# Rescheduling the transposes, late splits and row statistics of the pipelined attention layer, with earlier placement of the row maxima in the sync queue

A Trainium2 kernel in raw Bass, reviewed for correctness before it was run.

## The reference

~~~python
import numpy as np
import jax
import jax.numpy as jnp
def _softmax(x, axis=-1):
    return jax.nn.softmax(x, axis=axis)
def _gelu(x):
    return jax.nn.gelu(x, approximate=True)
def _silu(x):
    return jax.nn.silu(x)
def _sigmoid(x):
    return jax.nn.sigmoid(x)
def _layernorm(x, axis=-1, eps=1e-05):
    m = jnp.mean(x, axis=axis, keepdims=True)
    v = jnp.var(x, axis=axis, keepdims=True)
    return (x - m) / jnp.sqrt(v + eps)
def _scatter_add(tgt, idx, src, axis=0):
    return tgt.at[idx].add(src)
def _segment_sum(src, seg, n):
    return jax.ops.segment_sum(src, seg, n)
kernel_name = 'mk_cond_seq_d1_seqx_r4_3995c1'
def setup_inputs(seed: int=0):
    np.random.seed(seed)
    _w = jnp.asarray
    def _rec_inputs():
        import jax
        import jax.numpy as jnp
        _rk = jax.random.key(seed)
        x = 7.22e-05 + 1 * jax.random.normal(jax.random.fold_in(_rk, 1), (8, 512, 256), jnp.float32)
        _lenS = 512 - jax.random.randint(jax.random.fold_in(_rk, 7), (8,), 0, max(1, 512 // 4) + 1, jnp.int32)
        _lenS2 = 512 - jax.random.randint(jax.random.fold_in(_rk, 8), (8,), 0, max(1, 512 // 4) + 1, jnp.int32)
        cond_2048 = 0.00386106 + 1.00199 * jax.random.normal(jax.random.fold_in(_rk, 11), (8, 512), jnp.float32)
        _validS = jnp.arange(512)[None, :] < _lenS[:, None]
        _validS2 = jnp.arange(512)[None, :] < _lenS2[:, None]
        _causal = jnp.tril(jnp.ones((512, 512), dtype=bool))
        mask_BxS_ff1 = jnp.where(jnp.ones((8, 512), dtype=bool), 1.0, 0.0).astype(jnp.float32)
        return (x, cond_2048, mask_BxS_ff1)
    x, cond_2048, mask_BxS_ff1 = _rec_inputs()
    def _L0_cond_setup():
        import jax, jax.numpy as jnp
        import numpy as np
        B, T, D, H, TE = (8, 256, 256, 16, 512)
        LN_EPS = 1e-05
        def layer_norm(x, w, b):
            m = jnp.mean(x, axis=-1, keepdims=True)
            v = jnp.var(x, axis=-1, keepdims=True)
            return (x - m) / jnp.sqrt(v + LN_EPS) * w + b
        key = jax.random.key(seed)
        ks = jax.random.split(key, 8)
        s = lambda k, sh: jax.random.normal(k, sh, jnp.float32) * 0.02
        return dict(x=jax.random.normal(ks[0], (B, T, D), jnp.float32), emb=jax.random.normal(ks[1], (B, TE), jnp.float32), src_mask=jnp.ones((B, T), jnp.float32), norm_w=jnp.ones((D,), jnp.float32), norm_b=jnp.zeros((D,), jnp.float32), q_w=s(ks[2], (D, D)), q_b=jnp.zeros((D,), jnp.float32), k_w=s(ks[3], (D, D)), k_b=jnp.zeros((D,), jnp.float32), v_w=s(ks[4], (D, D)), v_b=jnp.zeros((D,), jnp.float32), emb_w=s(ks[5], (TE, 2 * D)), emb_b=jnp.zeros((2 * D,), jnp.float32), sb_norm_w=jnp.ones((D,), jnp.float32), sb_norm_b=jnp.zeros((D,), jnp.float32), out_w=s(ks[6], (D, D)), out_b=jnp.zeros((D,), jnp.float32))
    _L0_cond_all = _L0_cond_setup()
    _L0_cond_in = {k: v for k, v in _L0_cond_all.items() if k in ('norm_w', 'norm_b', 'q_w', 'q_b', 'k_w', 'k_b', 'v_w', 'v_b', 'emb_w', 'emb_b', 'sb_norm_w', 'sb_norm_b', 'out_w', 'out_b')}
    del _L0_cond_all
    return {'x': x, 'cond_2048': cond_2048, 'mask_BxS_ff1': mask_BxS_ff1, 'L0_cond_norm_w': _L0_cond_in['norm_w'], 'L0_cond_norm_b': _L0_cond_in['norm_b'], 'L0_cond_q_w': _L0_cond_in['q_w'], 'L0_cond_q_b': _L0_cond_in['q_b'], 'L0_cond_k_w': _L0_cond_in['k_w'], 'L0_cond_k_b': _L0_cond_in['k_b'], 'L0_cond_v_w': _L0_cond_in['v_w'], 'L0_cond_v_b': _L0_cond_in['v_b'], 'L0_cond_emb_w': _L0_cond_in['emb_w'], 'L0_cond_emb_b': _L0_cond_in['emb_b'], 'L0_cond_sb_norm_w': _L0_cond_in['sb_norm_w'], 'L0_cond_sb_norm_b': _L0_cond_in['sb_norm_b'], 'L0_cond_out_w': _L0_cond_in['out_w'], 'L0_cond_out_b': _L0_cond_in['out_b']}
def reference(x, cond_2048, mask_BxS_ff1, L0_cond_norm_w, L0_cond_norm_b, L0_cond_q_w, L0_cond_q_b, L0_cond_k_w, L0_cond_k_b, L0_cond_v_w, L0_cond_v_b, L0_cond_emb_w, L0_cond_emb_b, L0_cond_sb_norm_w, L0_cond_sb_norm_b, L0_cond_out_w, L0_cond_out_b):
    import jax
    import jax.numpy as jnp
    def _L0_cond_ref(x, emb, src_mask, norm_w, norm_b, q_w, q_b, k_w, k_b, v_w, v_b, emb_w, emb_b, sb_norm_w, sb_norm_b, out_w, out_b):
        import jax, jax.numpy as jnp
        import numpy as np
        B, T, D, H, TE = (8, 256, 256, 16, 512)
        LN_EPS = 1e-05
        def layer_norm(x, w, b):
            m = jnp.mean(x, axis=-1, keepdims=True)
            v = jnp.var(x, axis=-1, keepdims=True)
            return (x - m) / jnp.sqrt(v + LN_EPS) * w + b
        Bx, Tx, Dx = x.shape
        xn = layer_norm(x, norm_w, norm_b)
        q = (xn @ q_w + q_b).reshape(Bx, Tx, H, -1)
        k = (xn @ k_w + k_b).reshape(Bx, Tx, H, -1)
        att = jnp.einsum('bnhl,bmhl->bnmh', q, k)
        mask = src_mask.reshape(Bx, 1, Tx, 1)
        att = att + (1.0 - mask) * -1000000.0
        att = jax.nn.softmax(att, axis=2)
        v = ((xn @ v_w + v_b) * src_mask[:, :, None]).reshape(Bx, Tx, H, -1)
        y = jnp.einsum('bnmh,bmhl->bnhl', att, v).reshape(Bx, Tx, Dx)
        e = jax.nn.silu(emb) @ emb_w + emb_b
        scale, shift = jnp.split(e[:, None, :], 2, axis=2)
        h = layer_norm(y, sb_norm_w, sb_norm_b) * (1.0 + scale) + shift
        h = jax.nn.silu(h) @ out_w + out_b
        return x + h
    x = _L0_cond_ref(x, cond_2048, mask_BxS_ff1, L0_cond_norm_w, L0_cond_norm_b, L0_cond_q_w, L0_cond_q_b, L0_cond_k_w, L0_cond_k_b, L0_cond_v_w, L0_cond_v_b, L0_cond_emb_w, L0_cond_emb_b, L0_cond_sb_norm_w, L0_cond_sb_norm_b, L0_cond_out_w, L0_cond_out_b)
    return x
_drawn_inputs = setup_inputs
def setup_inputs(seed=0):
    import zlib
    import numpy as np
    out = dict(_drawn_inputs(seed))
    spreads = {'L0_cond_norm_w': (1.0, 0.6),
     'L0_cond_norm_b': (0.0, 0.272),
     'L0_cond_q_b': (0.0, 0.8),
     'L0_cond_k_b': (0.0, 2.0),
     'L0_cond_v_b': (0.0, 0.1),
     'L0_cond_emb_b': (0.0, 0.1),
     'L0_cond_sb_norm_w': (1.0, 0.2),
     'L0_cond_sb_norm_b': (0.0, 0.364),
     'L0_cond_out_b': (0.0, 0.1)}
    factors = {'L0_cond_q_w': 2.667}
    for name, (base, spread) in spreads.items():
        noise = np.random.default_rng([zlib.crc32(name.encode()), seed]).standard_normal(out[name].shape)
        drawn = base * np.exp(spread * noise) if base else spread * noise
        out[name] = jnp.asarray(drawn.astype(out[name].dtype))
    for name, factor in factors.items():
        out[name] = (out[name] * factor).astype(out[name].dtype)
    return out
~~~

## The kernel before

This version passed the check below.

Parts that the change does not touch are left out, as marked.

~~~python
from contextlib import ExitStack
import concourse.bass as bass
from concourse import mybir
F32 = mybir.dt.float32
BF16 = mybir.dt.bfloat16
ALU = mybir.AluOpType
ACT = mybir.ActivationFunctionType
AXIS_X = mybir.AxisListType.X
P = 128
B, T, D = 8, 512, 256
HEADS = 16
HD = D // HEADS
TE = 512
EPS = 1e-5
MASKED = 1000000.0
CH = T // P
KD = D // P
KE = TE // P
GH = 4
NG = HEADS // GH
GC = GH * HD
STEPS = NG * CH
UNITS = STEPS * GH
MAX_LEAD = 6
PAIRS = GH // 2
P_SLOTS = 4
ST_BANKS = 2
PARTS = 3
COPIES = PARTS + 1
HALF = P // 2
ROWS_PROD = 3 * HD
ROWS_MX = PARTS + ROWS_PROD
ROW_MAX = ROWS_MX
ROWS_ALL = HALF + ROWS_MX
VW = 32
X_DMAS = 2
WEIGHT_DMAS = 2 * KD + 2 + 2
EMB_DMAS = 6
ROW_DMAS = 10
TWO_ONES = 1.0 + 0x3F80 / 2 ** 23
A, Z, AZ = (0,), (1,), (0, 1)
JOBS = {
    0: ("proj", 3, 0, AZ), 1: ("xturn", 0, 1, AZ), 2: ("xturn", 1, 1, AZ),
    3: ("proj", 0, 1, A), 4: ("proj", 0, 1, Z), 5: ("vproj", 0, 1, A), 6: ("vproj", 0, 1, Z),
    7: ("proj", 1, 1, A), 8: ("proj", 1, 1, Z), 9: ("vproj", 1, 1, A), 10: ("vproj", 1, 1, Z),
    11: ("proj", 2, 1, A), 12: ("proj", 2, 1, Z), 13: ("outp", 0, -1, A), 14: ("outp", 0, -1, Z),
    15: ("outp", 1, -1, AZ),
}
FIRST_JOBS = {1: ("xturn", 0, 1, AZ), 2: ("xturn", 1, 1, AZ), 3: ("proj", 0, 1, AZ), 5: ("vproj", 0, 1, AZ),
              6: ("proj", 1, 1, AZ), 7: ("vproj", 1, 1, AZ), 8: ("proj", 2, 1, AZ)}
SIDE = {1: ("yturn", 3, -1), 6: ("yturn", 0, 0), 7: ("hturn", 0, -1), 9: ("hturn", 1, -1),
        11: ("yturn", 1, 0), 14: ("yturn", 2, 0)}
TURNS = {2: 1, 6: 2, 10: 3, 14: 4}
TURN_OF = {3: 2, 0: 6, 1: 10, 2: 14}
LATE = {(1, 2): ("proj", 3, 0), (6, 0): ("proj", 0, 1), (8, 2): ("hturn", 0, -1), (10, 0): ("proj", 1, 1),
        (11, 0): ("hturn", 1, -1), (14, 0): ("proj", 2, 1)}
LATE_FIRST = {(8, 0): ("proj", 1, 1), (14, 1): ("proj", 2, 1)}
X_STAT = {(11, 2): (0,), (12, 2): (1,), (13, 0): (2,), (13, 2): (3,), (14, 2): (4,)}
Y_STAT = {(3, 0): (0,), (3, 2): (1,), (4, 0): (2,), (4, 2): (3,), (5, 0): (4,)}
X_STAT_FIRST = 5
TURN_STEP = 8
EMBEDDING_STEP = 11
WARM_FIRST = {2: 5, 8: 10}
WARM_MASK = 12
WARM_MAX = 5
WARM_LAST = 18
WARM_TAIL = 5
def work_at(table, b, step):
    if step not in table or not job_exists(table[step][0], b, table[step][2]):
        return None
    kind, i, db = table[step][0:3]
    return (kind, i, b + db) + table[step][3:]
def job_at(b, step):
    if step < 0:
        b, step = b - 1, step + STEPS
    return work_at(FIRST_JOBS if isinstance(b, int) and b == -1 else JOBS, b, step)
def side_at(b, step):
    if step < 0:
        b, step = b - 1, step + STEPS
    return work_at(SIDE, b, step)
def late_at(b, step, place):
    return work_at(LATE_FIRST if isinstance(b, int) and b == -1 else LATE, b, (step, place))
def turn_at(b, step):
    i = TURNS.get(step)
    if i is None or not exists(b + i // NG):
        return None
    return i % NG, b + i // NG
def exists(batch):
    return not isinstance(batch, int) or 0 <= batch < B
def job_exists(kind, b, db):
    if isinstance(b, int) and b == B and kind in ("hturn", "outp"):
        return False
    return exists(b + db)
def wait(engine, semaphore, count):
    if not isinstance(count, int) or count > 0:
        engine.wait_ge(semaphore, count)
def wait_apart(engine, met, semaphore, count):
    if not isinstance(count, int):
        engine.wait_ge(met, 1)
    wait(engine, semaphore, count)
def attention_layer(nc, x, cond, mask, norm_w, norm_b, q_w, q_b, k_w, k_b, v_w, v_b,
                    emb_w, emb_b, sb_w, sb_b, out_w, out_b, out):
    with ExitStack() as ctx:
        def sb(name, shape, dt=F32):
            return ctx.enter_context(nc.sbuf_tensor(name, shape, dt))
        def psum(name, shape, dt=F32):
            return ctx.enter_context(nc.psum_tensor(name, shape, dt))
        def sem(name):
            return ctx.enter_context(nc.semaphore(name))
        w_qk = sb("w_qk", [P, KD, NG, 2 * GC])
        w_v = sb("w_v", [P, KD, D])
        w_o = sb("w_o", [P, KD, D])
        w_e = sb("w_e", [P, KE, 2 * D])
        nw_col = sb("nw_col", [P, KD])
        nb_col = sb("nb_col", [P, KD])
        sbw_col = sb("sbw_col", [P, KD])
        sbb_col = sb("sbb_col", [P, KD])
        eb_col = sb("eb_col", [P, 2 * KD])
        qkb_col = sb("qkb_col", [P, NG])
        vb_row = sb("vb_row", [P, D])
        ob_row = sb("ob_row", [P, D])
        ident = sb("ident", [P, P])
        exponent = sb("exponent", [P, CH])
        cond_in = sb("cond_in", [B, TE])
        cond_tanh = sb("cond_tanh", [B, TE])
        cond_silu = sb("cond_silu", [B, TE])
        cond_t = sb("cond_t", [P, KE, B])
        emb_t = sb("emb_t", [P, 2 * KD, B])
        mod_full = sb("mod_full", [P, 2, KD, B])
        mod_half = sb("mod_half", [P, 2, KD, B])
        mod_now = sb("mod_now", [P, 2, KD])
        mask_in = sb("mask_in", [B, T])
        mask_bias = sb("mask_bias", [B, T])
        mask_rest = sb("mask_rest", [B, 2, T])
        mask_parts = sb("mask_parts", [B, PARTS, T], BF16)
        mask_col = sb("mask_col", [P, CH, B])
        mask_now = sb("mask_now", [P, CH])
        warm_in = sb("warm_in", [P, T], BF16)
# ... lines 139 to 177 left out
        qk_dram = nc.dram_tensor("qk_dram", (NG, COPIES, HD, 2 * GH, T), BF16, kind="Internal").ap()
        mask_dram = nc.dram_tensor("mask_dram", (B, PARTS, T), BF16, kind="Internal").ap()
# ... lines 180 to 214 left out
        pv_done = sem("pv_done")
        turned = {k: sem(f"{k}_done") for k in ("proj", "yturn", "cturn", "xturn", "hturn", "outp", "vproj")}
        max_done = sem("max_done")
        exp_done = sem("exp_done")
# ... lines 219 to 249 left out
        def emptied(kind, i, batch):
            if kind == "proj":
                return part0_ready, NG * batch + i + 1
            if kind == "yturn":
                return y_ready, NG * batch + i + 1
            of = {"xturn": xt_ready, "vproj": v_plain_ready, "hturn": h_lin_ready, "outp": out_ready}[kind]
            return of, 2 * batch + i + 1
        first_ps = {("xturn", 0): job_ps[:, :], ("xturn", 1): mx_ps[0][:, 0, :], ("proj", 0): mx_ps[0][:, 1, :],
                    ("vproj", 0): mx_ps[1][:, 0, :], ("proj", 1): mx_ps[1][:, 1, :], ("vproj", 1): job_ps[:, :],
                    ("proj", 2): st_ps[0][:, :]}
        def job_bank(kind, i, b):
            return first_ps[kind, i] if isinstance(b, int) and b == -1 else job_ps[:, :]
# ... lines 262 to 299 left out
        def _(pe):
            def keep_warm(ps, count):
                for _ in range(count):
                    pe.matmul(ps[:, :], warm_in[:, 0:P], warm_in[:, :], start=True, stop=True)
            pe.wait_ge(warm_ready, 1)
            keep_warm(pv_ps, 8)
# ... lines 306 to 324 left out
            def max_quad(b, t):
# ... lines 326 to 336 left out
                for j in range(PAIRS):
# ... lines 338 to 343 left out
                    for half in range(2):
                        base, h = HALF * half, PAIRS * half + j
                        pe.matmul(mx_ps[j][:, half, :], q_rows[base:base + ROWS_MX, g, h, c * P:(c + 1) * P],
                                  k_rows[base:base + ROWS_MX, g, h, :], start=True, stop=True,
                                  tile_position=(base, 0)).then_inc(max_ready, 1)
            def max_turn(b, t):
# ... lines 350 to 354 left out
            def st_unit(b, t, h):
# ... lines 356 to 365 left out
                pe.matmul(st_ps[u % ST_BANKS][:, :], k_rows[0:ROWS_ALL, g, h, c * P:(c + 1) * P],
                          q_rows[0:ROWS_ALL, g, h, :], start=True, stop=True).then_inc(st_ready, 1)
            def pv_step(b, t):
                b, t = (b, t - 1) if t else (b - 1, STEPS - 1)
# ... lines 370 to 378 left out
                for h in range(GH):
                    mm = pe.matmul(pv_ps[VW * h:VW * (h + 1), :], v_rows[:, c, g * GH + h, :], probs[:, t % P_SLOTS, h, :],
                                   start=(c == 0), stop=(c == CH - 1), tile_position=(0, VW * h), skip_group_check=True)
                mm.then_inc(pv_done, 1)
            def last_rows():
# ... lines 384 to 400 left out
            def job(t, b):
# ... lines 402 to 405 left out
                if freed:
                    wait(pe, *freed)
                if kind == "proj":
                    if isinstance(d, int) and d == 0 and i == 0:
                        pe.wait_ge(weights_loaded, WEIGHT_DMAS * 16)
# ... lines 411 to 433 left out
            def side(t, b):
# ... lines 435 to 447 left out
                pe.wait_ge(max_done, PAIRS * (STEPS * mb + step) + 1)
                if kind == "yturn":
                    pe.wait_ge(yt_ready, NG * d + i + 1)
                    for c in range(CH):
# ... lines 452 to 480 left out
        def _(act):
# ... lines 482 to 492 left out
            def read_job(b, t, half):
# ... lines 494 to 496 left out
                ps = job_bank(kind, i, b if t >= 0 else b - 1)
                if kind == "proj" and half == 1:
                    if isinstance(d, int) and d == 0 and 0 < i < 3:
                        fill_half(i - 1)
# ... lines 501 to 503 left out
                elif half == 1:
                    return
                elif kind == "proj":
                    act.wait_ge(turned["proj"], NG * d + i + 1)
                    wait(act, rest_ready, NG * d + i)
                    act.activation(qk_full[:, :], ps, ACT.Identity, bias=qkb_col[:, i:i + 1])
                elif kind == "xturn":
                    act.wait_ge(turned["xturn"], KD * d + i + 1)
                    wait(act, turned["proj"], NG * d)
                    act.activation(x_norm_t[:, i, :], ps, ACT.Identity, bias=nb_col[:, i:i + 1],
                                   scale=nw_col[:, i:i + 1]).then_inc(xt_ready, 1)
# ... lines 515 to 519 left out
            def read_side(b, t, half):
                if not side_at(b, t) or side_at(b, t)[0] != "hturn":
                    return
                _, i, d = side_at(b, t)
                if half == 0:
                    act.wait_ge(turned["hturn"], KD * d + i + 1)
                    act.wait_ge(mod_ready, d + 1)
                    wait(act, h_ready, KD * d)
# ... lines 528 to 541 left out
            def yt_copy(b, t):
# ... lines 543 to 546 left out
                act.wait_ge(pv_done, STEPS * b + CH * (g + 1))
                wait(act, turned["yturn"], NG * b + g)
                act.copy(y_t[:, :], pv_ps[:, :]).then_inc(yt_ready, 1)
            def body(b):
# ... lines 551 to 578 left out
        def _(dve):
# ... lines 580 to 610 left out
            def embedding():
# ... lines 612 to 621 left out
                dve.tensor_scalar(mod_half[:, :, :, :], mod_full[:, :, :, :], 0.5, None, ALU.mult).then_inc(setup_done, 1)
            def max_pair(b, t, j):
                ahead = t + MAX_LEAD
                mb, step = (b, ahead) if ahead < STEPS else (b + 1, ahead - STEPS)
# ... lines 626 to 631 left out
                by_pair = negmax[:, g % 2, :].rearrange("p (a j c) -> p a j c", a=2, c=CH)
                dve.tensor_reduce(by_pair[:, :, j, c], mx_ps[j][:, :, :], AXIS_X, ALU.max, negate=True).then_inc(max_done, 1)
            def stats(src, raw, c, ready):
                dve.bn_stats(raw[:, c, :], src[:, c, :]).then_inc(ready, 1)
# ... lines 636 to 661 left out
            def read_job(b, t):
                if side_at(b, t) and side_at(b, t)[0] == "yturn":
                    _, i, d = side_at(b, t)
                    by_head = mx_ps[0][:, 0, :].rearrange("p (c h w) -> p c h w", h=GH, w=VW)
                    dve.wait_ge(turned["yturn"], NG * d + i + 1)
                    wait(dve, y_ready, NG * d + i)
                    dve.reciprocal(y_recip[:, :, :], by_head[:, :, :, HD]).then_inc(recip_ready, 1)
# ... lines 669 to 681 left out
            def late_job(b, t, place):
                if not late_at(b, t, place):
                    return
                kind, i, d = late_at(b, t, place)
                if kind == "proj":
                    n = NG * d + i
                    dve.wait_ge(rest_ready, n + 1)
                    wait(dve, copies_saved, 16 * COPIES * n)
                    dve.tensor_copy(qk_parts[:, 1, :], qk_rest[:, :]).then_inc(part1_ready, 1)
                elif kind == "hturn":
                    dve.wait_ge(h_tanh_ready, KD * d + i + 1)
                    wait(dve, turned["outp"], 2 * d)
# ... lines 694 to 696 left out
                if at == 0:
                    dve.wait_ge(x_loaded, X_DMAS * 16 * (d + 1))
                    wait(dve, x_norm_ready, CH * d)
                if at < CH:
                    stats(x_in, x_stats, at, x_bn)
                else:
                    moments(x_stats, x_mv, x_negmean, x_vareps, x_bn, x_stat_ready, d)
            def y_stat(d, at):
                if at == 0:
                    dve.wait_ge(y_ready, NG * (d + 1))
                    wait(dve, y_norm_ready, CH * d)
                if at < CH:
                    stats(y, y_stats, at, y_bn)
                else:
                    moments(y_stats, y_mv, y_negmean, y_vareps, y_bn, y_stat_ready, d)
            def stats_at(b, t, place):
                first = isinstance(b, int) and b == -1
                if exists(b + 2) and not first:
                    for at in X_STAT.get((t, place), ()):
                        x_stat(b + 2, at)
                if first and (t, place) == (X_STAT_FIRST, 0):
                    for at in range(CH + 1):
                        x_stat(1, at)
                if exists(b - 1) and not last_body(b):
                    for at in Y_STAT.get((t, place), ()):
                        y_stat(b - 1, at)
            def last_stats(part):
                dve.wait_ge(y_ready, NG * (B - 1) + NG - 1 + part)
                first, stop = ((0, D - GC), (D - GC, D))[part]
                for c in range(CH):
                    dve.bn_stats(y_last_stats[:, c, part, :], y[:, c, first:stop]).then_inc(y_bn, 1)
            def last_rows():
                done = 2 * CH * (B - 1)
                dve.wait_ge(y_bn, done + 2 * CH)
                dve.memset(spacer[:, :], 0.0)
                for c in range(CH):
                    dve.bn_aggr(y_mv[:, c, :], y_last_stats[:, c, :, :].rearrange("p a s -> p (a s)")).then_inc(y_bn, 1)
                dve.wait_ge(y_bn, done + 3 * CH)
                dve.tensor_scalar(y_negmean[:, :], y_mv[:, :, 0], -1.0, None, ALU.mult)
                dve.tensor_scalar(y_vareps[:, :], y_mv[:, :, 1], EPS, None, ALU.add).then_inc(y_stat_ready, 1)
                dve.wait_ge(y_rstd_ready, B)
                dve.wait_ge(turned["hturn"], KD * (B - 1))
                for half in range(2):
                    c = 2 * half + 1
                    dve.tensor_scalar(y_norm[:, c, :], y[:, c, :], y_negmean[:, c:c + 1], y_rstd[:, c:c + 1],
                                      ALU.add, ALU.mult).then_inc(last_norm[half], 1)
                dve.wait_ge(mod_ready, B)
                dve.wait_ge(turned["outp"], 2 * (B - 1))
                for half in range(2):
                    at = half * 2 * P
                    dve.wait_ge(last_turned, KD * half + KD)
                    for k in (1, 0):
                        if k == 0:
                            dve.wait_ge(last_tanh, KD * half + 1)
                        dve.tensor_scalar(h_lin[:, k, at:at + 2 * P], last_ps[half][k][:, 0:2 * P], mod_now[:, 0, k:k + 1],
                                          mod_now[:, 1, k:k + 1], ALU.mult, ALU.add).then_inc(last_lin, 1)
                    dve.wait_ge(last_tanh, KD * half + KD)
                    dve.wait_ge(last_lin, KD * half + KD)
                    dve.scalar_tensor_tensor(h_t[:, :, at:at + 2 * P], h_tanh[:, :, at:at + 2 * P], 1.0,
                                             h_lin[:, :, at:at + 2 * P], ALU.add, ALU.mult).then_inc(last_h, 1)
                dve.wait_ge(res_ready, B)
                dve.wait_ge(out_saved, 2 * 16 * (B - 1))
                for half in range(2):
                    dve.wait_ge(turned["outp"], 2 * (B - 1) + half + 1)
                    dve.tensor_tensor(out_sb[:, 2 * half:2 * half + 2, :], last_out[half][:, :].rearrange("p (c f) -> p c f", f=D),
                                      x_res[:, 2 * half:2 * half + 2, :], ALU.add).then_inc(out_ready, 1)
            def body(b):
                if isinstance(b, int) and b == -1:
                    for at in range(CH + 1):
                        x_stat(0, at)
                    half_norm(x_in, x_norm, x_negmean, x_rstd, x_rstd_ready, x_norm_ready, 0)
                    mask_rows()
                    first_parts()
                    silu_of_cond()
                    dve.memset(k_rows[0:HALF + P // 4, NG // 2:NG, :, :].bitcast(F32), TWO_ONES).then_inc(k_preset, 1)
                for t in range(STEPS):
                    read_job(b, t - 1)
                    late_job(b, t, 0)
                    stats_at(b, t, 0)
                    split_max(b, t)
                    late_job(b, t, 1)
                    max_pair(b, t, 0)
                    stats_at(b, t, 1)
                    max_pair(b, t, 1)
                    late_job(b, t, 2)
                    stats_at(b, t, 2)
                    if t == 0 and isinstance(b, int) and b == 0:
                        embedding()
                    if t == TURN_STEP - 1 and isinstance(b, int) and b == -1:
                        dve.wait_ge(cond_turned, 1)
                        dve.tensor_copy(cond_t[:, :, :], st_ps[1][:, 0:KE * B].rearrange("p (k b) -> p k b", b=B)).then_inc(cond_ready, 1)
                    if last_body(b) and 0 < t < 3:
                        last_stats(t - 1)
                if last_body(b):
                    last_rows()
            run(dve, body, B - 2)
        @block.gpsimd
        def _(pool):
            pool.memset(ident[:, :], 1.0).then_inc(pool_chain, 1)
            pool.memset(exponent[:, :], -0.5)
            pool.wait_ge(pool_chain, 1)
            pool.affine_select(ident[:, :], ident[:, :], pattern=[[-1, P]], compare_op=ALU.is_equal, fill=0.0,
                               base=0, channel_multiplier=1).then_inc(consts_ready, 1)
            pool.wait_ge(consts_ready, 1)
            def preset_q(first):
                groups, done = slice(first, first + 2), 3 * first // 2
                pool.memset(q_rows[0:HALF + P // 4, groups, :, :].bitcast(F32), 0.0).then_inc(q_preset, 1)
                pool.wait_ge(q_preset, done + 1)
                pool.memset(q_rows[0:P // 4, groups, 0:PAIRS, :].bitcast(F32), TWO_ONES).then_inc(q_preset, 1)
                pool.wait_ge(q_preset, done + 2)
                pool.memset(q_rows[HALF:HALF + P // 4, groups, PAIRS:GH, :].bitcast(F32), TWO_ONES).then_inc(q_preset, 1)
                pool.wait_ge(q_preset, done + 3)
            preset_q(0)
            def presets():
                pool.wait_ge(part2_ready, 1)
                preset_q(NG // 2)
                pool.memset(v_rows[:, :, :, :], 0.0).then_inc(pool_chain, 1)
                pool.wait_ge(pool_chain, 2)
                pool.memset(v_rows[:, :, :, HD:HD + 1], 1.0).then_inc(pool_chain, 1)
                pool.wait_ge(pool_chain, 3)
            def root(vareps, rstd, stat_ready, rstd_ready, d):
                pool.wait_ge(stat_ready, d + 1)
                pool.tensor_tensor(rstd[:, :], vareps[:, :], exponent[:, :], ALU.pow).then_inc(rstd_ready, 1)
            def scale(src, dst, negmean, rstd, rstd_ready, norm_ready, d, chunks):
                wait_apart(pool, consts_ready, rstd_ready, d + 1)
                for c in range(chunks):
                    pool.tensor_scalar(dst[:, c, :], src[:, c, :], negmean[:, c:c + 1], rstd[:, c:c + 1],
                                       ALU.add, ALU.mult).then_inc(norm_ready, 1)
            def last_norms():
                pool.wait_ge(y_stat_ready, B)
                pool.tensor_tensor(y_rstd[:, :], y_vareps[:, :], exponent[:, :], ALU.pow).then_inc(y_rstd_ready, 1)
                pool.wait_ge(y_rstd_ready, B)
                for half in range(2):
                    c = 2 * half
                    pool.tensor_scalar(y_norm[:, c, :], y[:, c, :], y_negmean[:, c:c + 1], y_rstd[:, c:c + 1],
                                       ALU.add, ALU.mult).then_inc(last_norm[half], 1)
            def take_rest(b, i, db):
                if not exists(b + db):
                    return
                n = NG * (b + db) + i
                pool.wait_ge(part0_ready, n + 1)
                wait(pool, part1_ready, n)
                wait(pool, part2_ready, n)
                pool.tensor_tensor(qk_rest[:, :], qk_full[:, :], qk_parts[:, 0, :], ALU.subtract).then_inc(rest_ready, 1)
            def take_part2(b, i, db):
                if not exists(b + db):
                    return
                n = NG * (b + db) + i
                pool.wait_ge(part1_ready, n + 1)
                wait(pool, copies_saved, 16 * COPIES * n)
                pool.tensor_tensor(qk_parts[:, 2, :], qk_rest[:, :], qk_parts[:, 1, :], ALU.subtract).then_inc(part2_ready, 1)
            def values(b, g):
                if not exists(b):
                    return
                n = NG * b + g
                pool.wait_ge(v_plain_ready, 2 * (b + 1))
                wait(pool, v_ready, n)
                pool.tensor_tensor(v_biased[:, :, :], v_plain[:, :, g * GC:(g + 1) * GC],
                                   vb_row[:, g * GC:(g + 1) * GC].unsqueeze(1).broadcast_to((P, CH, GC)),
                                   ALU.add).then_inc(v_biased_ready, 1)
                pool.wait_ge(v_biased_ready, n + 1)
                wait(pool, pv_done, STEPS * (b - 1) + CH * (g + 1))
# ... lines 859 to 865 left out
                scale(x_in, x_norm, x_negmean, x_rstd, x_rstd_ready, x_norm_ready, d, chunks)
            def body(b):
                if isinstance(b, int) and b == -1:
                    x_norms(0, 1)
                    presets()
                take_rest(b, 3, 0)
                take_part2(b, 3, 0)
                values(b, 3)
                if exists(b + 1):
                    if isinstance(b, int) and b == -1:
                        pool.wait_ge(mask_col_ready, 1)
                    wait_apart(pool, consts_ready, v_ready, NG * (b + 1))
                    pool.tensor_copy(mask_now[:, :], mask_col[:, :, bass.ds(b + 1, 1)].rearrange("p c b -> p (c b)")
                                     ).then_inc(now_ready, 1)
                if not (isinstance(b, int) and b == -1):
                    take_rest(b, 0, 1)
                if exists(b - 1) and not last_body(b):
                    wait(pool, turned["hturn"], KD * (b - 1))
                    root(y_vareps, y_rstd, y_stat_ready, y_rstd_ready, b - 1)
                if not (isinstance(b, int) and b == -1):
                    take_part2(b, 0, 1)
                if exists(b - 1):
                    if last_body(b):
                        last_norms()
                    else:
                        scale(y, y_norm, y_negmean, y_rstd, y_rstd_ready, y_norm_ready, b - 1, CH)
                    wait(pool, h_lin_ready, KD * (b - 1))
                    if isinstance(b, int) and b == 1:
                        pool.wait_ge(setup_done, 1)
                    pool.tensor_copy(mod_now[:, :, :], mod_half[:, :, :, bass.ds(b - 1, 1)].rearrange("p a k b -> p a (k b)")
                                     ).then_inc(mod_ready, 1)
                if exists(b - 1):
                    pool.wait_ge(res_loaded, 16 * b)
                    pool.tensor_tensor(x_res[:, :, :], x_res[:, :, :],
                                       ob_row[:, :].unsqueeze(1).broadcast_to((P, CH, D)), ALU.add).then_inc(res_ready, 1)
                take_rest(b, 1, 1)
                take_part2(b, 1, 1)
                if exists(b + 1):
                    pool.wait_ge(now_ready, b + 2)
                values(b + 1, 0)
                values(b + 1, 1)
                take_rest(b, 2, 1)
                take_part2(b, 2, 1)
                values(b + 1, 2)
                if exists(b + 2):
                    x_norms(b + 2, CH)
            run(pool, body, B - 2)
        @block.sync
        def _(sp):
            def load_x(d):
                for c in range(X_DMAS):
                    sp.dma_start(x_in[:, 2 * c:2 * c + 2, :], batch_of(x_dram, d)[:, 2 * c:2 * c + 2, :]).then_inc(x_loaded, 16)
            load_x(0)
            with nc.allow_non_contiguous_dma(reason="small vectors, once"):
                for dst, src in ((nb_col, norm_b), (nw_col, norm_w)):
                    sp.dma_start(dst[:, :], src.rearrange("(k p) -> p k", p=P)).then_inc(norm_loaded, 16)
                sp.dma_start(cond_in[:, :], cond[:, :]).then_inc(cond_loaded, 16)
                sp.dma_start(mask_in[:, :], mask[:, :]).then_inc(mask_loaded, 16)
                loads = [(w_qk[:, k, :, n * GC:(n + 1) * GC], w[k * P:(k + 1) * P, :].rearrange("p (g c) -> p g c", c=GC))
                         for k in range(KD) for n, w in enumerate((q_w, k_w))]
                for n, src in enumerate((q_b, k_b)):
                    loads.append((qkb_col[n * GC:(n + 1) * GC, :], src.rearrange("(g c) -> c g", c=GC)))
                loads.append((w_v[:, :, :], v_w.rearrange("(k p) n -> p k n", p=P)))
                loads.append((vb_row[:, :], v_b.rearrange("(a n) -> a n", a=1).broadcast_to((P, D))))
                assert len(loads) == WEIGHT_DMAS
                for dst, src in loads:
                    sp.dma_start(dst, src).then_inc(weights_loaded, 16)
                loads = [(sbw_col[:, :], sb_w.rearrange("(k p) -> p k", p=P)),
                         (sbb_col[:, :], sb_b.rearrange("(k p) -> p k", p=P)),
                         (eb_col[:, :], emb_b.rearrange("(k p) -> p k", p=P)),
                         (ob_row[:, :], out_b.rearrange("(a n) -> a n", a=1).broadcast_to((P, D))),
                         (w_e[:, :, :], emb_w.rearrange("(k p) n -> p k n", p=P)),
                         (w_o[:, :, :], out_w.rearrange("(k p) n -> p k n", p=P))]
                assert len(loads) == EMB_DMAS
                for dst, src in loads:
                    sp.dma_start(dst, src).then_inc(emb_loaded, 16)
            sp.wait_ge(x_norm_ready, CH)
            load_x(1)
            sp.wait_ge(maskp_ready, 1)
            sp.dma_start(mask_dram[:, :, :], mask_parts[:, :, :]).then_inc(mask_saved, 16)
            def spread(b, i, db, turns_first):
                d, n = b + db, NG * (b + db) + i
                def save(copy, part, ready):
                    sp.wait_ge(ready, n + 1)
                    sp.dma_start(qk_dram[i, copy].rearrange("l h t -> h l t"), qk_parts[:, part, :]
                                 ).then_inc(copies_saved, 16)
                first = isinstance(d, int) and d == 0
                if exists(d):
                    save(0, 0, part0_ready)
                    save(1, 0, part0_ready)
                if turns_first:
                    place_max(b, i)
                if exists(d):
                    save(2, 1, part1_ready)
                    save(3, 2, part2_ready)
                    if first and i == 0:
                        sp.wait_ge(mask_saved, 16)
                        sp.wait_ge(q_preset, 3)
                        sp.wait_ge(k_preset, 1)
                    if first and i == 2:
                        sp.wait_ge(k_preset, 2)
                        sp.wait_ge(q_preset, 6)
                    for half in range(2):
                        sp.dma_start(k_rows[HALF * half:HALF * half + PARTS, i, PAIRS * half:PAIRS * (half + 1), :],
                                     mask_dram[bass.ds(d, 1)].rearrange("a s t -> (a s) t").unsqueeze(1).broadcast_to(
                                         (PARTS, PAIRS, T))).then_inc(rows_filled[i], 16)
                if not turns_first:
                    place_max(b, i)
                if exists(d):
                    sp.wait_ge(copies_saved, 16 * COPIES * (n + 1))
                    for half in range(1 if first and i < 2 else 2):
                        fill_rows(sp, i, half)
            def place_max(b, i):
                if not turn_at(b, TURN_OF[i]):
                    return
                g, d = turn_at(b, TURN_OF[i])
                sp.wait_ge(max_split, NG * d + g + 1)
                for part in range(1 if isinstance(d, int) and d == 0 and g == 0 else 2):
                    sp.dma_start(max_row(g, part), max_parts[:, g % 2, part:part + 1, :]).then_inc(max_filled[g], 16)
            def body(b):
                if exists(b - 1):
                    wait_apart(sp, maskp_ready, out_ready, 2 * (b - 1))
                    sp.dma_start(x_res[:, :, :], batch_of(x_dram, b - 1)).then_inc(res_loaded, 16)
                spread(b, 3, 0, True)
                spread(b, 0, 1, False)
                if exists(b + 2) and not (isinstance(b, int) and b == -1):
                    wait_apart(sp, maskp_ready, x_norm_ready, CH * (b + 2))
                    load_x(b + 2)
                spread(b, 1, 1, False)
                spread(b, 2, 1, isinstance(b, int) and b == -1)
                for i in range(2):
                    if exists(b - 1):
                        wait_apart(sp, maskp_ready, out_ready, 2 * (b - 1) + i + 1)
                        sp.dma_start(batch_of(out_dram, b - 1)[:, 2 * i:2 * i + 2, :], out_sb[:, 2 * i:2 * i + 2, :]
                                     ).then_inc(out_saved, 16)
            run(sp, body, B - 2)
            sp.wait_ge(out_saved, 2 * 16 * B)
_INS = ["x", "cond_2048", "mask_BxS_ff1", "L0_cond_norm_w", "L0_cond_norm_b", "L0_cond_q_w", "L0_cond_q_b",
        "L0_cond_k_w", "L0_cond_k_b", "L0_cond_v_w", "L0_cond_v_b", "L0_cond_emb_w", "L0_cond_emb_b",
        "L0_cond_sb_norm_w", "L0_cond_sb_norm_b", "L0_cond_out_w", "L0_cond_out_b"]
def kernel(**inputs):
    import numpy as _np
    import concourse.bacc as _bacc
    from concourse import mybir as _mybir
    from concourse.bass_utils import run_bass_kernel_spmd as _run
    nc = _bacc.Bacc("TRN2", target_bir_lowering=False, num_devices=1)
    arrays, args = {}, []
    for name in _INS:
        a = _np.ascontiguousarray(inputs[name])
        arrays[f"in_{name}"] = a
        args.append(nc.dram_tensor(f"in_{name}", a.shape, _mybir.dt.from_np(a.dtype), kind="ExternalInput").ap())
    args.append(nc.dram_tensor("out_0", (B, T, D), F32, kind="ExternalOutput").ap())
    attention_layer(nc, *args)
    r = _run(nc, [arrays], core_ids=[0])
    return r.results[0]["out_0"]
~~~

## The change

The change evens out the sixteen-step schedule. Every `yturn` now comes one step after its group's last PV product, and the second `hturn` moves to step 11, with its SiLU product late in step 12 just before `outp`. On the vector engine the first max reduction of a step runs ahead of the late work at place 1, so TensorE gets its max bank back sooner. On the sync queue the row maxima are always sent before the second and third bf16 parts, so the score matmuls of the next group wait less.

~~~diff
--- before.py
+++ after.py
@@ -47,16 +47,16 @@
     15: ("outp", 1, -1, AZ),
 }
 FIRST_JOBS = {1: ("xturn", 0, 1, AZ), 2: ("xturn", 1, 1, AZ), 3: ("proj", 0, 1, AZ), 5: ("vproj", 0, 1, AZ),
               6: ("proj", 1, 1, AZ), 7: ("vproj", 1, 1, AZ), 8: ("proj", 2, 1, AZ)}
-SIDE = {1: ("yturn", 3, -1), 6: ("yturn", 0, 0), 7: ("hturn", 0, -1), 9: ("hturn", 1, -1),
-        11: ("yturn", 1, 0), 14: ("yturn", 2, 0)}
+SIDE = {1: ("yturn", 3, -1), 5: ("yturn", 0, 0), 7: ("hturn", 0, -1), 9: ("yturn", 1, 0),
+        11: ("hturn", 1, -1), 13: ("yturn", 2, 0)}
 TURNS = {2: 1, 6: 2, 10: 3, 14: 4}
 TURN_OF = {3: 2, 0: 6, 1: 10, 2: 14}
-LATE = {(1, 2): ("proj", 3, 0), (6, 0): ("proj", 0, 1), (8, 2): ("hturn", 0, -1), (10, 0): ("proj", 1, 1),
-        (11, 0): ("hturn", 1, -1), (14, 0): ("proj", 2, 1)}
+LATE = {(1, 2): ("proj", 3, 0), (6, 1): ("proj", 0, 1), (8, 2): ("hturn", 0, -1), (10, 1): ("proj", 1, 1),
+        (12, 2): ("hturn", 1, -1), (14, 1): ("proj", 2, 1)}
 LATE_FIRST = {(8, 0): ("proj", 1, 1), (14, 1): ("proj", 2, 1)}
-X_STAT = {(11, 2): (0,), (12, 2): (1,), (13, 0): (2,), (13, 2): (3,), (14, 2): (4,)}
+X_STAT = {(11, 0): (0,), (11, 2): (1,), (12, 0): (2,), (13, 0): (3,), (14, 2): (4,)}
 Y_STAT = {(3, 0): (0,), (3, 2): (1,), (4, 0): (2,), (4, 2): (3,), (5, 0): (4,)}
 X_STAT_FIRST = 5
 TURN_STEP = 8
 EMBEDDING_STEP = 11
@@ -773,10 +773,10 @@
                     read_job(b, t - 1)
                     late_job(b, t, 0)
                     stats_at(b, t, 0)
                     split_max(b, t)
+                    max_pair(b, t, 0)
                     late_job(b, t, 1)
-                    max_pair(b, t, 0)
                     stats_at(b, t, 1)
                     max_pair(b, t, 1)
                     late_job(b, t, 2)
                     stats_at(b, t, 2)
@@ -942,9 +942,9 @@
             sp.wait_ge(x_norm_ready, CH)
             load_x(1)
             sp.wait_ge(maskp_ready, 1)
             sp.dma_start(mask_dram[:, :, :], mask_parts[:, :, :]).then_inc(mask_saved, 16)
-            def spread(b, i, db, turns_first):
+            def spread(b, i, db):
                 d, n = b + db, NG * (b + db) + i
                 def save(copy, part, ready):
                     sp.wait_ge(ready, n + 1)
                     sp.dma_start(qk_dram[i, copy].rearrange("l h t -> h l t"), qk_parts[:, part, :]
@@ -952,10 +952,9 @@
                 first = isinstance(d, int) and d == 0
                 if exists(d):
                     save(0, 0, part0_ready)
                     save(1, 0, part0_ready)
-                if turns_first:
-                    place_max(b, i)
+                place_max(b, i)
                 if exists(d):
                     save(2, 1, part1_ready)
                     save(3, 2, part2_ready)
                     if first and i == 0:
@@ -968,10 +967,8 @@
                     for half in range(2):
                         sp.dma_start(k_rows[HALF * half:HALF * half + PARTS, i, PAIRS * half:PAIRS * (half + 1), :],
                                      mask_dram[bass.ds(d, 1)].rearrange("a s t -> (a s) t").unsqueeze(1).broadcast_to(
                                          (PARTS, PAIRS, T))).then_inc(rows_filled[i], 16)
-                if not turns_first:
-                    place_max(b, i)
                 if exists(d):
                     sp.wait_ge(copies_saved, 16 * COPIES * (n + 1))
                     for half in range(1 if first and i < 2 else 2):
                         fill_rows(sp, i, half)
@@ -985,15 +982,15 @@
             def body(b):
                 if exists(b - 1):
                     wait_apart(sp, maskp_ready, out_ready, 2 * (b - 1))
                     sp.dma_start(x_res[:, :, :], batch_of(x_dram, b - 1)).then_inc(res_loaded, 16)
-                spread(b, 3, 0, True)
-                spread(b, 0, 1, False)
+                spread(b, 3, 0)
+                spread(b, 0, 1)
                 if exists(b + 2) and not (isinstance(b, int) and b == -1):
                     wait_apart(sp, maskp_ready, x_norm_ready, CH * (b + 2))
                     load_x(b + 2)
-                spread(b, 1, 1, False)
-                spread(b, 2, 1, isinstance(b, int) and b == -1)
+                spread(b, 1, 1)
+                spread(b, 2, 1)
                 for i in range(2):
                     if exists(b - 1):
                         wait_apart(sp, maskp_ready, out_ready, 2 * (b - 1) + i + 1)
                         sp.dma_start(batch_of(out_dram, b - 1)[:, 2 * i:2 * i + 2, :], out_sb[:, 2 * i:2 * i + 2, :]
~~~

## The check

The check is the build for the chip, then a run in the instruction-level simulator with its race detector on. The run must end, and the outputs must be finite and agree with the reference within bounds. The ways it can end:

A. it passes
B. a data race: two accesses to the same memory (SBUF, PSUM or DRAM) that nothing orders, a PSUM bank conflict among them
C. a semaphore race: a wait that different increments can meet, or an increment or clear that is not ordered with a wait and can change what the wait sees
D. deadlock or hang: instructions wait on each other for ever, whether the build finds the cycle, the simulator stops, or the run times out
E. NaN or inf turns up in an output or on the way
F. wrong values: finite, but they differ from the reference by more than the check allows
G. a read of memory that was never written or still holds another tile's data, or an access out of bounds
H. the build refuses the kernel: no space, an operand or instruction that the hardware rules do not allow, or a check of the builder such as low-precision accumulation
I. the chip stops the program with an error

## The review, before the run

The five engines run separate in-order streams joined only by semaphores (the Trainium skill, "Trainium Architecture — The Big Picture"). Moving table entries therefore mainly risks a cycle of waits, or a lost ordering on a single-buffered tensor.

**Least trusted: buffer `y`, DVE against Pool.** `y` has no batch slot. DVE fills one group's columns of batch b in `read_job` for a `yturn`. Pool reads batch b-1 from the same bytes in `scale(y, y_norm, ..., b - 1, CH)`. The write of group 0 of batch b must follow that read. The wait itself is in lines not shown, most likely on `y_norm_ready` at `CH * d` in `read_job`. The earlier version passed with the race detector on, and nothing else visible orders the two.

Pool's order in body b is:
- `take_rest(b, 0, 1)`
- `root(...)` for b-1
- `take_part2(b, 0, 1)`, which waits `part1_ready` at n + 1 with n = NG*(b+1)
- `scale(y, ...)`

So `scale` cannot start until DVE has done the late `proj 0` split.

Before the change, DVE did that split at (6, 0). It read `yturn 0` (side step 6) through `read_job(b, t - 1)` at the start of step 7. The split came first, so the order was sound.

After the change, `5: ("yturn", 0, 0)` makes DVE read it at the start of step 6. The split is now `(6, 1): ("proj", 0, 1)`, later in that step, after `read_job`, `split_max` and `max_pair(b, t, 0)`.

Numbers at b = 1:
- Pool waits `part1_ready` ≥ 9. The eight earlier increments are batch 0's n = 0, 1, 2, then (1,2), (6,1), (10,1), (14,1) of b = 0, then (1,2) of b = 1. The ninth is (6,1) of b = 1.
- DVE at step 6 must hold its write of batch 1's group 0 until `y_norm_ready` ≥ 4.
- Pool gives those four counts only after the ninth `part1_ready`.

Each waits for the other. Body 0 escapes because no batch precedes it. If the guard sits on TensorE's `yturn` instead, the cycle remains, since DVE first waits `turned["yturn"]`. If there were no guard, it would be a race.

**Sync queue.** `place_max` for step 6, 10 or 14 now waits `max_split` before `save(2, 1, part1_ready)`. DVE runs `split_max` before the place 1 split in those steps, so the orders agree. In body -1 only `spread(b, 2, 1)` has a turn, and it was already placed first. The first iteration keeps its order.

**Max rows.** Rewriting group g's row follows `max_split`. That count follows the max matmuls, which TensorE issues after the previous batch's scores for that group. Safe.

**`max_pair` before late place 1.** In body -1, `(14, 1)` splits group 2, while that step's max uses batch 0 step 4, group 1. There is no dependence.

**`yturn` timing.** Group 3 already ran one step after its last PV (step 1 of the next body). Groups 0 to 2 now match at 5, 9 and 13. Counts stay in order.

**`hturn 1`.** Side 11 and late (12, 2) repeat the offset of side 7 and late (8, 2). `h_ready` comes before `outp` at step 13. `h_lin_ready` and `turned["hturn"]` keep their order.

**x statistics.** Pieces 0 to 4 stay in order. `load_x(b + 2)` follows `spread(b, 0, 1)`, which needs DVE only through step 6, so (11, 0) adds no cycle of its own.

**Job bank and parts.** `proj 1` is read around step 9 and needs `proj 0`'s copies, which need DVE step 6. `proj 2` around step 13 needs DVE step 10. Both fit.

**Numerics, shapes, space.** No arithmetic, shape, dtype or allocation changes.

Chances: A 4%, B 6%, C 1%, D 86%, E 0.5%, F 1%, G 0.5%, H 0.5%, I 0.5%.

Forecast: D

## The result

The version deadlocked.

~~~text
DeadlockException: Deadlock detected!
simulate(): machine quiescent with 12 timeline(s) still parked — deadlock:
  core 0 I-2530: parked on SemWait { wait: SyncWait { sync_type: semaphore, id: 141, ant_name: Some("st_ready"), wait_mode: sem_ge_imm, wait_value: Some(91), wait_reg: None }, receive_overhead_ns: 8 }
  core 0 I-2532: parked on DeviceAcquire { device: Engine { engine: Activation, component: WAIT_STAGE }, role: OTHER, parts: DeviceParts { mask: 65535, mode: 0 } }
  core 0 I-2534: parked on DeviceAcquire { device: Engine { engine: Activation, component: WAIT_STAGE }, role: OTHER, parts: DeviceParts { mask: 65535, mode: 0 } }
  core 0 I-3548: parked on SemWait { wait: SyncWait { sync_type: semaphore, id: 171, ant_name: Some("y_norm_ready"), wait_mode: sem_ge_imm, wait_value: Some(4), wait_reg: None }, receive_overhead_ns: 7 }
  core 0 I-3550: parked on DeviceAcquire { device: Engine { engine: DVE, component: WAIT_STAGE }, role: OTHER, parts: DeviceParts { mask: 65535, mode: 0 } }
  core 0 I-4571: parked on SemWait { wait: SyncWait { sync_type: semaphore, id: 154, ant_name: Some("part1_ready"), wait_mode: sem_ge_imm, wait_value: Some(9), wait_reg: None }, receive_overhead_ns: 8 }
  core 0 I-5065: parked on SemWait { wait: SyncWait { sync_type: semaphore, id: 156, ant_name: Some("max_split"), wait_mode: sem_ge_imm, wait_value: Some(7), wait_reg: None }, receive_overhead_ns: 0 }
  core 0 I-788: parked on DeviceAcquire { device: Engine { engine: PE, component: WAIT_STAGE }, role: OTHER, parts: DeviceParts { mask: 65535, mode: 0 } }
  core 0 I-788: parked on SemWait { wait: SyncWait { sync_type: semaphore, id: 163, ant_name: Some("y_ready"), wait_mode: sem_ge_imm, wait_value: Some(5), wait_reg: None }, receive_overhead_ns: 29 }
  core 0 I-789: parked on DeviceAcquire { device: Engine { engine: PE, component: WAIT_STAGE }, role: OTHER, parts: DeviceParts { mask: 65535, mode: 0 } }
  core 0 I-791: parked on DeviceAcquire { device: Engine { engine: PE, component: WAIT_STAGE }, role: OTHER, parts: DeviceParts { mask: 65535, mode: 0 } }
  Core 0: DVE waits for PL, PL waits for DVE.
  The program has branches, so an instruction said to be still to come may never run.
  Core 0: DVE is stuck at I-3548 (TensorTensor, kernel.py:671): y_norm_ready (Sem171) is 0 and must be >= 4. PL I-4574 (TensorScalarPtr, kernel.py:823) would add 1, but comes 2 instructions after I-4571, where PL is stuck; 15 more instructions would add to it.
[cut]
~~~

## The repair

A later version passed the same check. Against the failing version:

~~~diff
--- before.py
+++ after.py
@@ -50,19 +50,19 @@
               6: ("proj", 1, 1, AZ), 7: ("vproj", 1, 1, AZ), 8: ("proj", 2, 1, AZ)}
 SIDE = {1: ("yturn", 3, -1), 5: ("yturn", 0, 0), 7: ("hturn", 0, -1), 9: ("yturn", 1, 0),
         11: ("hturn", 1, -1), 13: ("yturn", 2, 0)}
 TURNS = {2: 1, 6: 2, 10: 3, 14: 4}
 TURN_OF = {3: 2, 0: 6, 1: 10, 2: 14}
 LATE = {(1, 2): ("proj", 3, 0), (6, 1): ("proj", 0, 1), (8, 2): ("hturn", 0, -1), (10, 1): ("proj", 1, 1),
         (12, 2): ("hturn", 1, -1), (14, 1): ("proj", 2, 1)}
 LATE_FIRST = {(8, 0): ("proj", 1, 1), (14, 1): ("proj", 2, 1)}
 X_STAT = {(11, 0): (0,), (11, 2): (1,), (12, 0): (2,), (13, 0): (3,), (14, 2): (4,)}
-Y_STAT = {(3, 0): (0,), (3, 2): (1,), (4, 0): (2,), (4, 2): (3,), (5, 0): (4,)}
+Y_STAT = {(2, 2): (0,), (3, 0): (1,), (3, 2): (2,), (4, 0): (3, 4)}
 X_STAT_FIRST = 5
 TURN_STEP = 8
 EMBEDDING_STEP = 11
 WARM_FIRST = {2: 5, 8: 10}
 WARM_MASK = 12
 WARM_MAX = 5
 WARM_LAST = 18
 WARM_TAIL = 5
 def work_at(table, b, step):
@@ -871,30 +871,29 @@
                 take_rest(b, 3, 0)
                 take_part2(b, 3, 0)
                 values(b, 3)
                 if exists(b + 1):
                     if isinstance(b, int) and b == -1:
                         pool.wait_ge(mask_col_ready, 1)
                     wait_apart(pool, consts_ready, v_ready, NG * (b + 1))
                     pool.tensor_copy(mask_now[:, :], mask_col[:, :, bass.ds(b + 1, 1)].rearrange("p c b -> p (c b)")
                                      ).then_inc(now_ready, 1)
-                if not (isinstance(b, int) and b == -1):
-                    take_rest(b, 0, 1)
-                if exists(b - 1) and not last_body(b):
-                    wait(pool, turned["hturn"], KD * (b - 1))
-                    root(y_vareps, y_rstd, y_stat_ready, y_rstd_ready, b - 1)
-                if not (isinstance(b, int) and b == -1):
-                    take_part2(b, 0, 1)
                 if exists(b - 1):
                     if last_body(b):
                         last_norms()
                     else:
+                        wait(pool, turned["hturn"], KD * (b - 1))
+                        root(y_vareps, y_rstd, y_stat_ready, y_rstd_ready, b - 1)
                         scale(y, y_norm, y_negmean, y_rstd, y_rstd_ready, y_norm_ready, b - 1, CH)
+                if not (isinstance(b, int) and b == -1):
+                    take_rest(b, 0, 1)
+                    take_part2(b, 0, 1)
+                if exists(b - 1):
                     wait(pool, h_lin_ready, KD * (b - 1))
                     if isinstance(b, int) and b == 1:
                         pool.wait_ge(setup_done, 1)
                     pool.tensor_copy(mod_now[:, :, :], mod_half[:, :, :, bass.ds(b - 1, 1)].rearrange("p a k b -> p a (k b)")
                                      ).then_inc(mod_ready, 1)
                 if exists(b - 1):
                     pool.wait_ge(res_loaded, 16 * b)
                     pool.tensor_tensor(x_res[:, :, :], x_res[:, :, :],
                                        ob_row[:, :].unsqueeze(1).broadcast_to((P, CH, D)), ALU.add).then_inc(res_ready, 1)
~~~

## Which parts matter

Each of these was run through the same check:

- only the part of the repair at lines 59 to 59 (from `Y_STAT = {(3, 0): (0,), (3, 2): (1,), (4, 0): (2,), (4, 2): (3,), (5, `) of the failing version: deadlocked, as before
- only the part of the repair at lines 880 to 886 (from `if not (isinstance(b, int) and b == -1):`) of the failing version: deadlocked, as before
- only the part of the repair at lines 891 to 892 (from `scale(y, y_norm, y_negmean, y_rstd, y_rstd_ready, y_norm_ready, b - 1,`) of the failing version: failed with a data race ("RaceCondition: Single-core race (core 0) / WRITE(qk_rest) without proper synchronization with prior op READ(qk_rest) which is Pool instruction #41, but this WRITE is only synchronized with Pool instructions through #40. / Prior Instruction I-4507 :  PL TensorTensor wait:S[copies_saved]>=256 out=[dt.bfloat16@qk_parts_set+1024:[[1536, 128], [1, 512]]] in=[dt.float32@qk_rest_set:[[512, 128], [1, 512]], dt.bfloat16@qk_parts_set+512:[[1536, 128], [1, 512]]] op=AluOpType.subtract  update:S[part2_ready]++1")
- the repair without its part at lines 59 to 59 (from `Y_STAT = {(3, 0): (0,), (3, 2): (1,), (4, 0): (2,), (4, 2): (3,), (5, `) of the failing version: passed the check
- the repair without its part at lines 880 to 886 (from `if not (isinstance(b, int) and b == -1):`) of the failing version: failed with a data race ("RaceCondition: Single-core race (core 0) / WRITE(qk_rest) without proper synchronization with prior op READ(qk_rest) which is Pool instruction #41, but this WRITE is only synchronized with Pool instructions through #40. / Prior Instruction I-4507 :  PL TensorTensor wait:S[copies_saved]>=256 out=[dt.bfloat16@qk_parts_set+1024:[[1536, 128], [1, 512]]] in=[dt.float32@qk_rest_set:[[512, 128], [1, 512]], dt.bfloat16@qk_parts_set+512:[[1536, 128], [1, 512]]] op=AluOpType.subtract  update:S[part2_ready]++1")
- the repair without its part at lines 891 to 892 (from `scale(y, y_norm, y_negmean, y_rstd, y_rstd_ready, y_norm_ready, b - 1,`) of the failing version: deadlocked, as before

## Why

**The cycle.** `y` has one copy, so DVE may write group 0 of batch 1 only after Pool has normalised batch 0 out of the same bytes. DVE guards that write with `y_norm_ready`. The parked wait is for 4, which is CH × 1.

Pool's order in body 1 of the failing version is:
1. `take_rest(b, 0, 1)`
2. `root(...)` for batch 0
3. `take_part2(b, 0, 1)`, with n = NG × 2 = 8, so it waits for `part1_ready` ≥ 9
4. `scale(y, y_norm, ...)`, whose four instructions raise `y_norm_ready`

DVE's order at t = 6 of body 1 is:
1. `read_job(b, t - 1)`, which with `5: ("yturn", 0, 0)` writes group 0 of batch 1 and waits for `y_norm_ready` ≥ 4
2. `split_max(b, t)` and `max_pair(b, t, 0)`
3. `late_job(b, t, 1)`, which with `(6, 1): ("proj", 0, 1)` gives the ninth `part1_ready`

Pool stops at its third item, ahead of `scale`. DVE stops at its first, ahead of the split. Each waits for something that comes later in the other's stream. The tool says the same: I-4571 waits for `part1_ready` 9, and I-3548 sees `y_norm_ready` at 0 and needs 4. It adds that Pool's next increment "comes 2 instructions after I-4571". Body 0 escapes because its guard is CH × 0.

The remaining waits hang on this cycle. PE wants `y_ready` 5 (NG × 1 + 0 + 1), which follows DVE's blocked write. SP wants `max_split` 7 (NG × 1 + 2 + 1), which `split_max` gives later in the same DVE step. ACT wants scores that PE has not issued.

**What in the change causes it.** The deciding edit is the `yturn` of group 0 moving from side step 6 to 5. The old DVE read came at t = 7, after the split at (6, 0). Moving the split from (6, 0) to (6, 1) is not needed for the cycle: place 0 also follows `read_job` in step 6. No run separates the two edits.

**The repair.** The cure is the reordering of Pool's body. `root` and `scale` now come first, and `take_rest(b, 0, 1)` and `take_part2(b, 0, 1)` come after. `scale` then no longer stands behind the late split of step 6; with the `turned["hturn"]` count of the body before, it waits for the row statistics, which DVE finishes by step 5, so DVE's wait at step 6 can be met. Then `part1_ready` 9 arrives and Pool goes on. This removes the cycle and leaves the guard on `y` in place.

The reordering consists of two parts, the deletion at lines 880 to 886 and the insertion at 891 to 892, and it needs both.
- Both together, without `Y_STAT`, passed.
- The deletion alone drops `take_rest`, `root` and `take_part2` outright. Its deadlock message is not shown. By the code it should stop at another place, since `rest_ready` for n = 4 is never raised in body 0.
- The insertion alone runs `take_rest` and `take_part2` twice. The race follows: `copies_saved` ≥ 256 is 16 × 4 × 4, so n = 4. The repeated `take_rest` asks `part2_ready` for 4, while the read it must follow gives the fifth count. That race comes from the half repair alone.

`Y_STAT` has no part in the cure: alone it deadlocked, and the repair passed without it. The other edits (`place_max`, `max_pair`, `X_STAT`, `hturn`) stayed unchanged in the passing version.

By the waits shown, moving only `take_part2` behind `scale`, or returning the `yturn` to step 6, should also break the cycle; neither was run.

## On a chip

The same hang would come on a chip: Pool and DVE would each wait on a count that the other can give only later in its own in-order stream, and the run would end by the execution timeout. This rests on the code's order of waits and on the Trainium skill, "Debugging Trainium Hangs", which names an unsatisfiable set of semaphore waits as a kernel-level cause of hangs.

## The review in hindsight

The review was right, letter and cause. The deciding step was to write out both streams around the single-buffered `y`: Pool's list from `take_rest(b, 0, 1)` to `scale(y, ...)`, and DVE's `read_job(b, t - 1)` set against the late split in step 6. Its numbers, "Pool waits `part1_ready` ≥ 9" and "`y_norm_ready` ≥ 4" at b = 1, are the two waits the tool printed. The guard on `y` stood in a line left out; the review inferred `y_norm_ready` at `CH * d` from the need to order write after read, and the tool confirmed it.

One refinement: it sets the old split at (6, 0) against the new one at (6, 1) without adding that by the code (6, 0) should have failed too, since `read_job` opens the step. The move of the `yturn` from 6 to 5 is enough by itself, as far as the code shows.

It closed the sync queue by finding that `split_max` precedes the split in DVE's order. The printed DVE loop shows that order, and the passing version keeps the new `place_max`; in the failing run SP's wait for `max_split` 7 hangs behind DVE's stop.

## What to carry to other kernels

When an entry of a schedule table moves to an earlier step, list for each single-buffered tensor it writes the engine that must first finish reading it, and every wait which stands ahead of that read in the reader's own stream. If the moved write waits for that read, and one of those waits can be met only by an instruction that now follows the moved one in the writer's own stream, the two engines block each other. Count it on the first trip whose guard is above zero, since here the trip before passed with a wait of CH × 0. A repair that moves a block must delete and insert together: either half alone failed here, one of them with a race of its own.
